# A change to a kernel

A Trainium2 kernel in Tile for eight cores. Each change is traced through the code before it is run; then its result is given, and at the end why.

## The inputs

From the reference program:

~~~python
kernel_name = 'mk_seq_preln_d2_jaxref_r4_d866c9'
~~~

The reference program's inputs, by name, type and shape, before any split over the cores:

~~~text
L0_attn_x: bfloat16 [16, 512, 256]
L0_attn_w_qkv: bfloat16 [256, 768]
L0_attn_b_qkv: bfloat16 [768]
L0_attn_w_out: bfloat16 [256, 256]
L0_attn_b_out: bfloat16 [256]
L0_ffn_U1: bfloat16 [256, 64]
L0_ffn_V1: bfloat16 [64, 1024]
L0_ffn_b1: bfloat16 [1024]
L0_ffn_U2: bfloat16 [1024, 64]
L0_ffn_V2: bfloat16 [64, 256]
L0_ffn_b2: bfloat16 [256]
L1_attn_Wqkv: bfloat16 [16, 48]
L1_attn_bqkv: bfloat16 [48]
L1_attn_Wr: bfloat16 [256, 256]
L1_attn_br: bfloat16 [256]
L1_ffn_w_up: bfloat16 [1024, 256]
L1_ffn_w_down: bfloat16 [256, 1024]
~~~

## The kernel

This version passes the check below. Parts that the changes do not touch are left out, as marked.

~~~python
from contextlib import ExitStack
import numpy as np
from concourse import mybir
from concourse.kernels.custom_comms.operand import get_peer_info
from concourse.libnrt import ArmIdentity
F32 = mybir.dt.float32
BF = mybir.dt.bfloat16
ACT = mybir.ActivationFunctionType
ALU = mybir.AluOpType
AX = mybir.AxisListType
SEQ = ("core_a", "core_b", "hbm")
def input_shard_spec():
    return {"L0_attn_x": (SEQ, None, None)}
SWITCH = 2
WINDOW = 0.3
SHIFT = 87.0
SMAX = 174.0
TRIG = 128
BUFS = {"mm": 2, "den": 2, "dd": 3}
MANUAL = {mybir.EngineType.Activation, mybir.EngineType.PE, mybir.EngineType.DVE}
LIMIT = float(np.exp(SMAX - SHIFT - 0.5))
class Weave:
    def __init__(self, banks):
        self.clk = {}
        self.done = {}
        self.table, self.rank = None, 0
        self.held = {}
        self.cap = {"O": 1, "F0": 1, "F1": 2}
        self.banks = banks
    def blocked(self, r):
        if r[0] == "bank":
            return not self.banks
        if r[0] == "lock":
            return self.held.get(r[1], 0) >= self.cap[r[1]]
        return r[1] not in self.done
    def run(self, *streams):
        live = []
        def start(gen, serial, t, prio):
            st = [gen, serial, t, None, t, False, prio]
            if advance(st):
                live.append(st)
        def advance(st):
            while True:
                try:
                    r = next(st[0])
                except StopIteration:
                    return False
                if isinstance(r, list):
                    st[3] = r
                    return True
                if r[0] in ("need", "lock", "bank"):
                    if self.blocked(r):
                        st[3] = r
                        return True
                    grant(st, r)
                elif r[0] == "floor":
                    st[2] = max(st[2], r[1] + 0.1)
                elif r[0] == "pipe":
                    st[5] = r[1]
                    if not r[1]:
                        st[2] = max(st[2], st[4])
                elif r[0] == "unlock":
                    self.held[r[1]] -= 1
                    self.done["free", r[1]] = st[2]
                elif r[0] == "done":
                    self.done[r[1]] = self.last if not st[1] else st[4]
                else:
                    start(r[1], r[2], self.last if not st[1] else st[4], st[6] + 0.1)
        def grant(st, r):
            if r[0] == "lock":
                self.held[r[1]] = self.held.get(r[1], 0) + 1
                if self.cap[r[1]] == 1:
                    st[2] = max(st[2], self.done.get(("free", r[1]), 0.0))
            elif r[0] == "need":
                st[2] = max(st[2], self.done[r[1]] + r[2])
        def plan(st):
            t = st[2]
            clk = {}
            pen = 0
            for e, c in st[3]:
                eng = e[0]
                if eng == "A" and len(e) > 1 and self.table not in (None, e):
                    c += 1.28
                    pen = SWITCH if st[6] <= self.rank else 0
                b = max(t, clk.get(eng, self.clk.get(eng, 0.0)))
                t = clk[eng] = b + c
            return b + pen, t, clk
        self.last = 0.0
        for gen, serial, t0, prio in streams:
            start(gen, serial, t0, prio)
        while live:
            moved = False
            cand = []
            for st in live:
                if isinstance(st[3], tuple):
                    if self.blocked(st[3]):
                        continue
                    grant(st, st[3])
                    st[3] = None
                    if not advance(st):
                        live.remove(st)
                    moved = True
                    break
                cand.append((*plan(st), st))
            if moved:
                continue
            assert cand, [x[3] for x in live]
            first = min(c[0] for c in cand) + WINDOW
            b, t, clk, st = max((c for c in cand if c[0] <= first), key=lambda c: (c[3][6], -c[0]))
            self.clk.update(clk)
            for e, c in st[3]:
                if e[0] == "A" and len(e) > 1:
                    self.table, self.rank = e, st[6]
            self.last = t
            st[4] = max(st[4], t + 0.12)
            if st[1] and not st[5]:
                st[2] = st[4]
            if not advance(st):
                live.remove(st)
def drain(gen):
    for r in gen:
        if isinstance(r, tuple) and r[0] == "spawn":
            drain(r[1])
def ac(n, k=1, psum=True):
    return k * (0.055 if psum else 0.095) + n * 0.000833
def dv(n, k=1, rate=1):
    return k * 0.067 + n / 960 / rate
class K:
    def __init__(self, tc, ins, outs):
        self.tc, self.nc, self.ins, self.out = tc, tc.nc, ins, outs[0]
    def load(self):
        nc, ins, cp = self.nc, self.ins, self.cp
        sp, ac = nc.sync, nc.scalar
        self.x = cp.tile([128, 8, 256], BF, name="x_in")
        xs = ins["L0_attn_x"]
        def ldx(s, h, eng):
            eng.dma_start(
                out=self.x[:, 4 * s + 2 * h:4 * s + 2 * h + 2, :],
                in_=xs[s, 256 * h:256 * h + 256, :].rearrange("(t p) d -> p t d", p=128),
            )
        def mat(key, rows, n, eng):
            t = cp.tile([128, rows // 128, n], BF, name="m_" + key)
            eng.dma_start(out=t[:], in_=ins[key][:, :].rearrange("(k p) n -> p k n", p=128))
            return t
        def row(key, n, eng):
            t = cp.tile([1, n], BF, name="r_" + key)
            eng.dma_start(out=t[:], in_=ins[key][:].rearrange("(o n) -> o n", o=1))
            return t
        ident = nc.inline_tensor(np.eye(128, dtype=np.float32), name="ident_c")
        self.idf = cp.tile([128, 128], F32, name="idf")
        self.ident = cp.tile([128, 128], BF, name="ident")
        ldx(0, 0, sp)
        ac.dma_start(out=self.idf[:], in_=ident[:, :])
        ldx(0, 1, sp)
        self.wqkv = mat("L0_attn_w_qkv", 256, 768, ac)
        self.bqkv = row("L0_attn_b_qkv", 768, ac)
        self.bq0 = self.wk.tile([128, 768], BF, name="bq0", bufs=1)
        ac.dma_start(out=self.bq0[:], in_=ins["L0_attn_b_qkv"][:].partition_broadcast(128))
        ldx(1, 0, sp)
        ldx(1, 1, sp)
        self.wuT = cp.tile([128, 2, 1024], BF, name="wuT")
        self.wdT = cp.tile([128, 8, 256], BF, name="wdT")
        sp.dma_start_transpose(out=self.wuT[:], in_=ins["L1_ffn_w_up"][:, :])
        sp.dma_start_transpose(out=self.wdT[:], in_=ins["L1_ffn_w_down"][:, :])
        self.mhalf = cp.tile([128, 4], F32, name="mhalf")
        nc.gpsimd.memset(self.mhalf[:], -0.5)
        self.phalf = cp.tile([128, 4], F32, name="phalf")
        nc.gpsimd.memset(self.phalf[:], 0.5)
        self.ones1 = cp.tile([1, 512], BF, name="ones1")
        nc.gpsimd.memset(self.ones1[:], 1.0)
        self.QK = {s: cp.tile([128, 4, 2, 16, 32], BF, name=f"QK{s}") for s in range(2)}
        self.qk_ones(0)
        nc.vector.tensor_copy(self.ident[:], self.idf[:])
        self.qk_ones(1)
        self.eps = cp.tile([128, 2], F32, name="eps")
        nc.vector.memset(self.eps[:, 0:1], 1e-5)
        nc.vector.memset(self.eps[:, 1:2], 1e-6)
        self.shift = cp.tile([128, 1], F32, name="shift")
        nc.vector.memset(self.shift[:], -SHIFT)
        self.onesP = cp.tile([128, 128], BF, name="onesP")
        nc.vector.memset(self.onesP[:], 1.0)
        self.onesf = cp.tile([128, 128], F32, name="onesf")
        nc.vector.memset(self.onesf[:], 1.0)
        self.V = {}
        for l in range(2):
            for s in range(2):
                self.V[l, s] = cp.tile([128, 4, 16, 17], BF, name=f"V{l}{s}")
        self.QT = {s: cp.tile([128, 4, 2, 512], BF, name=f"QT{s}") for s in range(2)}
        self.AT = {s: cp.tile([128, 4, 256], BF, name=f"AT{s}") for s in range(2)}
        xt = {s: cp.tile([128, 4, 256], F32, name=f"X{s}") for s in range(2)}
        self.X = {(k, s): xt[s] for k in range(3) for s in range(2)}
        self.xnT = {s: cp.tile([128, 2, 512], BF, name=f"xnT{s}") for s in range(2)}
        self.atT = {s: cp.tile([128, 2, 512], BF, name=f"atT{s}") for s in range(2)}
        self.PT = {s: cp.tile([128, 512], BF, name=f"PT{s}") for s in range(2)}
        self.QTT = {s: cp.tile([128, 512], BF, name=f"QTT{s}") for s in range(2)}
        self.H = {s: self.QK[s][:].rearrange("p a b c d -> p (a b c d)").rearrange("p (f n) -> p f n", f=8) for s in range(2)}
        self.y = cp.tile([128, 8, 256], BF, name="y")
        self.ok = cp.tile([128, 16, 16], F32, name="ok")
        self.fls = cp.tile([1, 8, 16], F32, name="fls")
        self.stage = {
            (s, a): nc.dram_tensor(f"stage{s}{a}", [8, 128, 512], BF) for s in range(2) for a in (0, 2)
        }
    def load2(self):
        nc, ins, cp = self.nc, self.ins, self.cp
        sp = nc.sync
        def mat(key, rows, n):
            t = cp.tile([128, rows // 128, n], BF, name="m_" + key)
            sp.dma_start(out=t[:], in_=ins[key][:, :].rearrange("(k p) n -> p k n", p=128))
            return t
        def row(key, n):
            t = cp.tile([128, n], BF, name="r_" + key)
            sp.dma_start(out=t[:], in_=ins[key][:].partition_broadcast(128))
            return t
        for l in range(2):
            for s in range(2):
                nc.gpsimd.memset(self.V[l, s][:, :, :, 16:17], 1.0)
        self.wo = mat("L0_attn_w_out", 256, 256)
        self.bo = row("L0_attn_b_out", 256)
        self.U1 = cp.tile([128, 2, 2, 64], BF, name="U1")
        self.V1 = cp.tile([128, 4, 128], BF, name="V1")
        self.V2 = cp.tile([128, 256], BF, name="V2")
        v1 = ins["L0_ffn_V1"][:, :].rearrange("r (j h f) -> h r j f", h=2, f=128)
        for h in range(2):
            sp.dma_start(out=self.U1[:, :, h, :], in_=ins["L0_ffn_U1"][:, :].rearrange("(k p) n -> p k n", p=128))
            sp.dma_start(out=self.V1[64 * h:64 * h + 64, :, :], in_=v1[h])
            sp.dma_start(out=self.V2[64 * h:64 * h + 64, :], in_=ins["L0_ffn_V2"][:, :])
        self.U2 = mat("L0_ffn_U2", 1024, 64)
        self.b2 = row("L0_ffn_b2", 256)
        b1 = cp.tile([128, 8], BF, name="b1")
        sp.dma_start(out=b1[:], in_=ins["L0_ffn_b1"][:].rearrange("(f p) -> p f", p=128))
        self.b1 = cp.tile([128, 8], F32, name="b1f")
        nc.gpsimd.tensor_copy(self.b1[:], b1[:])
        W = ins["L1_attn_Wqkv"]
        bq = ins["L1_attn_bqkv"]
        self.bd = {}
        self.bb = {}
        for qk in range(2):
            bt = cp.tile([128, 1], BF, name=f"bb{qk}")
            nc.gpsimd.memset(bt[:], 0.0)
            for hh in range(4):
                sp.dma_start(
                    out=bt[32 * hh:32 * hh + 16, :],
                    in_=bq[16 * qk:16 * qk + 16].rearrange("(p o) -> p o", o=1),
                )
            bf = cp.tile([128, 1], F32, name=f"bbf{qk}")
            nc.gpsimd.tensor_copy(bf[:], bt[:])
            self.bb[qk] = bf
            t = cp.tile([128, 128], BF, name=f"bd{qk}")
            nc.gpsimd.memset(t[:], 0.0)
            for r2 in range(2):
                for hh in range(4):
                    sp.dma_start(
                        out=t[64 * r2 + 16 * hh:64 * r2 + 16 * hh + 16, 32 * hh:32 * hh + 16],
                        in_=W[:, 16 * qk:16 * qk + 16],
                    )
            self.bd[qk] = t
        self.bdv = cp.tile([128, 128], BF, name="bdv")
        nc.gpsimd.memset(self.bdv[:], 0.0)
        for h in range(8):
            sp.dma_start(out=self.bdv[16 * h:16 * h + 16, 16 * h:16 * h + 16], in_=W[:, 32:48])
        self.bv = cp.tile([128, 16], BF, name="bv")
        sp.dma_start(out=self.bv[:], in_=bq[32:48].partition_broadcast(128))
        self.Wr = mat("L1_attn_Wr", 256, 256)
        self.br = row("L1_attn_br", 256)
    def qk_ones(self, s):
        self.nc.gpsimd.memset(self.QK[s][:, :, 0, :, 16:32], 0.25)
        self.nc.gpsimd.memset(self.QK[s][:, :, 1, :, 16:32], 1.0)
    def tern_sum(self):
        nc = self.nc
        self.tsum = self.cp.tile([128, 2], F32, name="tsum")
        for i, w in enumerate((self.wuT, self.wdT)):
            nc.scalar.activation(
                self.y[:].rearrange("p a b -> p (a b)"), w[:].rearrange("p a b -> p (a b)"), ACT.Abs,
                accum_out=self.tsum[:, i:i + 1],
            )
    def tern(self):
        nc, cp = self.nc, self.cp
        ps = self.ps.tile([128, 512], F32, name="mm", tag="mm")
        nc.tensor.matmul(ps[:, 0:2], lhsT=self.onesf[:], rhs=self.tsum[:], start=True, stop=True)
        thr = cp.tile([128, 2], F32, name="thr")
        nthr = cp.tile([128, 2], F32, name="nthr")
        nc.vector.tensor_scalar(thr[:], ps[:, 0:2], 0.5 / (1024 * 256), None, op0=ALU.mult)
        nc.vector.tensor_scalar(nthr[:], ps[:, 0:2], -0.5 / (1024 * 256), None, op0=ALU.mult)
        neg = self.y[:].rearrange("p a b -> p (a b)")
        for i, w in enumerate((self.wuT, self.wdT)):
            wf = w[:].rearrange("p a b -> p (a b)")
            nc.vector.tensor_scalar(neg, wf, nthr[:, i:i + 1], None, op0=ALU.is_lt)
            nc.vector.scalar_tensor_tensor(
                out=wf, in0=wf, scalar=thr[:, i:i + 1], in1=neg, op0=ALU.is_gt, op1=ALU.subtract
            )
    def bank(self, shape, dtype):
        tag, free = self.banks.pop(0)
        return (self.ps if tag == "mm" else self.sp).tile(shape, dtype, name="bk", tag=tag, bufs=BUFS[tag]), tag, free
    def pieces(self, jobs):
        held = []
        n = 0
        jobs = list(jobs)
        if len(jobs) > 1:
# ... lines 299 to 338 left out
    def ln(self, src, s, extra=None, act=False, its=(0, 4)):
# ... lines 340 to 342 left out
        mv = wk.tile([128, 4, 2], F32, name="mv", tag="mv", bufs=4)
        st = wk.tile([128, 4, 6], F32, name="st", tag="st", bufs=4)
# ... lines 345 to 352 left out
        rs = wk.tile([128, 4], F32, name="rs", tag="rs", bufs=4)
        if act:
            yield [("Ars", 0.1)]
            nc.scalar.activation(rs[:, 0:n], mv[:, 0:n, 1], ACT.Abs_reciprocal_sqrt, bias=self.eps[:, 0:1])
        else:
            yield [("P", 0.4 + n * 0.24 * (1 if extra is None else 2))]
            nc.gpsimd.tensor_scalar(rs[:, 0:n], mv[:, 0:n, 1], 1e-5, None, op0=ALU.add)
            nc.gpsimd.tensor_tensor(rs[:, 0:n], rs[:, 0:n], self.mhalf[:, 0:n], op=ALU.pow)
            if extra is not None:
                a_ = self.rms(mv, rs, n)
                yield [("V", 0.6)]
                rs = extra(a_, rs, n)
        nb = wk.tile([128, 4], F32, name="nb", tag="nb", bufs=4)
        yield [("V", 0.08)]
        nc.vector.scalar_tensor_tensor(
            out=nb[:, 0:n], in0=mv[:, 0:n, 0], scalar=-1.0, in1=rs[:, 0:n], op0=ALU.mult, op1=ALU.mult
        )
        xn = wk.tile([128, 4, 256], BF, name="xn", tag="xn", bufs=2)
        yield ("pipe", True)
        for k in (1, 0, 3, 2)[:n]:
            it = a + k
            yield [("A", 0.3) if k % 2 and act else ("P", 0.55) if k % 2 else ("V", 0.3)]
            if k % 2 and act:
                nc.scalar.activation(xn[:, it, :], src(it), ACT.Identity, scale=rs[:, k:k + 1], bias=nb[:, k:k + 1])
            else:
                (nc.gpsimd if k % 2 else nc.vector).tensor_scalar(
                    xn[:, it, :], src(it), rs[:, k:k + 1], nb[:, k:k + 1], op0=ALU.mult, op1=ALU.add
                )
        yield ("pipe", False)
        def job(half):
            def pre(pt):
                yield [("T", 0.5)]
                for i2 in range(2):
                    for kt in range(2):
                        nc.tensor.transpose(
                            pt[:, kt, i2, :], xn[:, a + 2 * half + i2, 128 * kt:128 * kt + 128], self.ident[:]
                        )
            def post(pt):
                c = 128 * a + 256 * half
                yield [("V", 0.36)]
                nc.vector.tensor_copy(self.xnT[s][:, :, c:c + 256], pt[:].rearrange("p k i c -> p k (i c)"))
            return [128, 2, 2, 128], BF, pre, post
        yield from self.pieces(job(h) for h in range(n // 2))
    def rms(self, mv, rs, n):
        nc = self.nc
        a = self.wk.tile([128, 4], F32, name="ra", tag="ra", bufs=2)
        nc.gpsimd.tensor_tensor(a[:, 0:n], mv[:, 0:n, 1], self.phalf[:, 0:n], op=ALU.pow)
        nc.gpsimd.tensor_tensor(a[:, 0:n], a[:, 0:n], rs[:, 0:n], op=ALU.mult)
        return a
    def qkv0(self, s, fast=False):
        nc, wk = self.nc, self.wk
        yield from self.ln(lambda it: self.x[:, 4 * s + it, :], s, act=fast)
        nrm = wk.tile([128, 4, 32], F32, name="nrm", tag="nrm", bufs=2)
        QK, V = self.QK[s], self.V[0, s]
        def job(it, c, o, n):
            def pre(p):
                yield [("T", n * (0.0018 if fast else 0.003))]
                for kt in range(2):
                    nc.tensor.matmul(
                        p[:, 0:n], lhsT=self.xnT[s][:, kt, 128 * it:128 * it + 128], rhs=self.wqkv[:, kt, o:o + n],
                        start=kt == 0, stop=fast and kt == 1,
                    )
                if not fast:
                    nc.tensor.matmul(
                        p[:, 0:n], lhsT=self.ones1[:, 0:128], rhs=self.bqkv[:, o:o + n], start=False, stop=True
                    )
            def post(p):
                pv = p[:, 0:n].rearrange("p (h d) -> p h d", d=16)
                bv = self.bq0[:, o:o + n].rearrange("p (h d) -> p h d", d=16)
                if c == 0 and fast:
                    yield [("V", 0.7)]
                    nc.vector.tensor_tensor(QK[:, it, 0, :, 0:16], pv[:, 0:16, :], bv[:, 0:16, :], op=ALU.add)
                    nc.vector.scalar_tensor_tensor(
                        out=QK[:, it, 1, :, 0:16], in0=pv[:, 16:32, :], scalar=-2.0, in1=bv[:, 16:32, :],
                        op0=ALU.mult, op1=ALU.add,
                    )
                elif c == 0:
# ... lines 430 to 434 left out
                    yield [("V", 0.35)]
                    nc.vector.tensor_tensor(V[:, it, :, 0:16], pv[:, 0:16, :], bv[:, 0:16, :], op=ALU.add)
                else:
                    yield [("A", 0.27)]
                    nc.scalar.copy(V[:, it, :, 0:16], pv[:, 0:16, :])
                if c == 0:
                    yield ("spawn", norms(it), True)
            return [128, 512], F32, pre, post
        def norms(it):
            sq = wk.tile([128, 2, 16, 16], F32, name="sq", tag="sq", bufs=2)
            yield [("A", 0.62)] if fast else [("P", 1.3)]
            for qk in range(2):
                v = QK[:, it, qk, :, 0:16]
                if fast:
                    nc.scalar.activation(sq[:, qk, :, :], v, ACT.Square)
                else:
                    nc.gpsimd.tensor_tensor(sq[:, qk, :, :], v, v, op=ALU.mult)
            yield [("V", 0.6)]
            nc.vector.tensor_reduce(
                out=nrm[:, it, :], in_=sq[:].rearrange("p q h d -> p (q h) d"), axis=AX.X, op=ALU.add
            )
            yield ("done", ("nrm", s, it))
        yield from self.pieces(job(it, c, o, n) for it in range(4) for c, (o, n) in enumerate(((0, 512), (512, 256))))
        yield ("pipe", False)
        for it in range(4):
            yield ("need", ("nrm", s, it), 0.1)
        lo = wk.tile([128, 4, 32], F32, name="lo", tag="lo", bufs=2)
        yield [("V", 1.2)]
        for step in range(4):
            for qk, o in ((0, 16), (1, 19)):
                n_, l_ = nrm[:, :, 16 * qk:16 * qk + 16], lo[:, :, 16 * qk:16 * qk + 16]
                sl = [QK[:, :, qk, :, o + j] for j in range(3)]
                if step == 0:
                    nc.vector.tensor_copy(sl[0], n_)
                elif step == 1:
                    nc.vector.tensor_tensor(l_, n_, sl[0], op=ALU.subtract)
                elif step == 2:
                    nc.vector.tensor_copy(sl[1], l_)
                else:
                    nc.vector.tensor_tensor(sl[2], l_, sl[1], op=ALU.subtract)
        def tjob(g):
            def pre(pt):
                yield [("T", 0.9)]
                for qk in range(2):
                    for it in range(4):
                        nc.tensor.transpose(
                            pt[:, qk, 128 * it:128 * it + 128],
                            QK[:, it, qk, 4 * g:4 * g + 4, :].rearrange("p h d -> p (h d)"), self.ident[:],
                        )
            def post(pt):
                alt = not fast or g % 2
                yield [("A", 0.9) if alt else ("V", 0.6)]
                if alt:
                    nc.scalar.copy(self.QT[s][:, g, :, :], pt[:])
                else:
                    nc.vector.tensor_copy(self.QT[s][:, g, :, :], pt[:])
                yield ("done", ("QT", s, g))
            return [128, 2, 512], BF, pre, post
        yield from self.pieces(tjob(g) for g in range(4))
    CH = (
        (384, ((1, 1, 1), (0, 0, 2))),
        (512, ((0, 2, 2), (1, 2, 2))),
        (384, ((3, 3, 1), (2, 2, 2))),
    )
    BASE = (0, 384, 896, 1280)
    OFF = {
        (1, 1): 0, (0, 0): 128, (0, 1): 256, (0, 2): 384, (0, 3): 512, (1, 2): 640, (1, 3): 768,
        (3, 3): 896, (2, 2): 1024, (2, 3): 1152,
    }
    CS = ((0,), (1, 2))
    def sc_mms(self, s, g, hh, c, rows):
        QT, r0 = self.QT[s], 32 * hh
        def mm(t, off, jb, q0, w):
            self.nc.tensor.matmul(
                t[:, off:off + w],
                lhsT=QT[r0:r0 + rows, g, 1, 128 * jb:128 * jb + 128],
                rhs=QT[r0:r0 + rows, g, 0, 128 * q0:128 * q0 + w],
                start=off == 0, stop=True, skip_group_check=True,
            )
        off = 0
        out = []
        for jb, q0, nq in self.CH[c][1]:
            out.append(lambda t, a=(off, jb, q0, 128 * nq): mm(t, *a))
            off += 128 * nq
        return out
    def sc_mm(self, t, s, g, hh, c, rows):
        for f in self.sc_mms(s, g, hh, c, rows):
            f(t)
    def newP(self, l, s, g):
        self.P[l, s, g] = self.pp.tile([128, 4, 1280], BF, name="P", tag="P")
    def dens(self):
        nc = self.nc
        todo = [(s, g, c, hh) for s in range(2) for g in range(4) for c in range(3) for hh in range(4)]
        ahead = []
        free = ["den", "den"]
        borrowed = False
        def issue():
            s, g, c, hh = todo[len(ahead)]
            tag = free.pop(0)
            t = (self.ps if tag == "mm" else self.sp).tile([128, 512], F32, name="bk", tag=tag, bufs=BUFS[tag])
            self.sc_mm(t, s, g, hh, c, 22)
            ahead.append((t, tag))
        for i, (s, g, c, hh) in enumerate(todo):
            if not borrowed and len(self.banks) == 2 and ("QT", 1, 3) in self.w.done:
                borrowed = True
                free += [b[0] for b in self.banks]
                self.banks.clear()
            while len(ahead) < len(todo) and free:
                s2, g2 = todo[len(ahead)][0:2]
                if len(ahead) > i and ("QT", s2, g2) not in self.w.done:
                    break
                yield ("need", ("QT", s2, g2), 0.2)
                issue()
            n = self.CH[c][0]
            yield [("Ars", 0.14 + n * 0.00084)]
            if (0, s, g) not in self.P:
                self.newP(0, s, g)
            t, tag = ahead[i]
            nc.scalar.activation(
                self.P[0, s, g][:, hh, self.BASE[c]:self.BASE[c + 1]], t[:, 0:n], ACT.Abs_reciprocal_sqrt,
                bias=self.eps[:, 1:2],
            )
            free.append(tag)
            if hh == 3:
                yield ("done", ("D", s, g, c))
        self.banks += [(f, self.w.last) for f in free]
    def dotss(self, order):
        nc = self.nc
        todo = [(s, g, half, c, hh) for s, g, half in order for c in self.CS[half] for hh in (3, 0, 1, 2)]
        ahead = []
        def issue():
            s, g, half, c, hh = todo[len(ahead)]
            t = self.sp.tile([128, 512], F32, name="sc", tag="dd", bufs=3)
            self.sc_mm(t, s, g, hh, c, 16)
            ahead.append(t)
        for i, (s, g, half, c, hh) in enumerate(todo):
            yield ("need", ("D", s, g, c), 0.2)
            while len(ahead) < min(i + 3, len(todo)) and ("QT", todo[len(ahead)][0], todo[len(ahead)][1]) in self.w.done:
                issue()
            n = self.CH[c][0]
            P = self.P[0, s, g]
            yield [("V", dv(n))]
            v = P[:, hh, self.BASE[c]:self.BASE[c + 1]]
            nc.vector.tensor_tensor(v, ahead[i][:, 0:n], v, op=ALU.mult)
            if (c, hh) not in ((0, 2), (2, 2)):
                continue
            a, b = (0, 384) if half == 0 else (384, 1280)
            if half:
                yield [("P", 1.85)]
                v = P[:, 3, a:b]
                nc.gpsimd.tensor_tensor(v, v, v, op=ALU.mult)
                yield ("done", ("T", s, g, half, 1))
            yield [("V", dv(1536, 1, 2) if half == 0 else dv(2688, 1, 2))]
            v = P[:, 0:3, a:b] if half else P[:, :, a:b]
            nc.vector.tensor_tensor(v, v, v, op=ALU.mult)
            yield ("done", ("T", s, g, half, 0))
            if not half:
                yield ("done", ("T", s, g, half, 1))
        self.banks += [("dd", self.w.last)] * 3
    def diag(self, P, half, strict):
        nc = self.nc
        o = 896 * half
        v = P[:, :, o:o + 256]
        nc.gpsimd.affine_select(
            out=v, in_=v, pattern=[[0, 8], [1, 128]], compare_op=ALU.is_gt if strict else ALU.is_ge,
            fill=1.0 if strict else 0.0, base=0, channel_multiplier=-1,
        )
    def pv(self, l, s, g, half):
        nc, wk = self.nc, self.wk
        yield [("P", 1.25)]
        self.diag(self.P[l, s, g], half, l == 1)
        if l == 1:
            for e in (2, 4)[1 - s:]:
                yield ("need", ("V1", s, e), 0.2)
        yield ("lock", "O")
        yield [("T", 0.4 + 0.6 * half)]
        V = self.V[l, s]
        O = self.op.tile([128, 2, 4, 17], F32, name="O", tag="O")
        first = True
        if l == 1:
            for i in range(2):
                it = 2 * half + i
                for jb in range(it + 1, 4):
                    nc.tensor.matmul(
                        O[:, i, :, :].rearrange("p h d -> p (h d)"), lhsT=self.onesP[:],
                        rhs=V[:, jb, 4 * g:4 * g + 4, :].rearrange("p h d -> p (h d)"),
                        start=first, stop=True, skip_group_check=True,
                    )
                    first = False
        for hh in range(4):
            h = 4 * g + hh
            P = self.P[l, s, g][:, hh, :]
            for i in range(2):
                it = 2 * half + i
                for jb in range(it + 1):
                    o = self.OFF[jb, it]
                    nc.tensor.matmul(
                        O[:, i, hh, :], lhsT=P[:, o:o + 128], rhs=V[:, jb, h, :],
                        start=first, stop=True, skip_group_check=True,
                    )
                    first = False
        yield [("V", 0.55)]
        rl = self.norm(O, s, g, 2 * half, 2)
        nc.gpsimd.tensor_scalar(
            self.ok[:, 8 * l + 4 * s + g, 8 * half:8 * half + 8], rl[:, 0:2, :].rearrange("p a b -> p (a b)"),
            1.0 / LIMIT, None, op0=ALU.is_ge,
        )
        yield ("unlock", "O")
        yield ("done", ("pv", l, s, g, half))
    def norm(self, O, s, g, a, n):
        nc, wk = self.nc, self.wk
        rl = wk.tile([128, 4, 4], F32, name="rl", tag="rl", bufs=3)
        nc.vector.reciprocal(rl[:, 0:n, :], O[:, :, :, 16])
        nc.vector.tensor_tensor(
            self.AT[s][:, a:a + n, 64 * g:64 * g + 64].rearrange("p t (h d) -> p t h d", d=16), O[:, :, :, 0:16],
            rl[:, 0:n, :].unsqueeze(3).to_broadcast([128, n, 4, 16]), op=ALU.mult,
        )
        return rl
    def ex(self, s, g, half):
        nc = self.nc
        for k in range(1 + half):
            for j in range(k + 1):
                yield ("need", ("T", s, g, half, j), 0.15)
            P = self.P[0, s, g]
            v = P[:, 2 * k:2 * k + 2, 384:1280] if half else P[:, :, 0:384]
            yield [("Aexp", ac(1536 if half == 0 else 1792, 2, False))]
            nc.scalar.activation(v, v, ACT.Exp, scale=0.25, bias=self.shift[:])
        yield ("done", ("E", s, g, half))
        yield ("spawn", self.pv(0, s, g, half), True)
    def oproj(self, s, w, X, halves=(0, 1)):
        nc = self.nc
        def tjob(half):
            def pre(pt):
                yield [("T", 0.5)]
                for i2 in range(2):
                    for kt in range(2):
                        nc.tensor.transpose(
                            pt[:, kt, i2, :], self.AT[s][:, 2 * half + i2, 128 * kt:128 * kt + 128], self.ident[:]
                        )
            def post(pt):
                yield [("V", 0.36)]
                nc.vector.tensor_copy(
                    self.atT[s][:, :, 256 * half:256 * half + 256], pt[:].rearrange("p k i c -> p k (i c)")
                )
            return [128, 2, 2, 128], BF, pre, post
        def job(half):
            def pre(p):
                yield [("T", 0.9)]
                for i2 in range(2):
                    it = 2 * half + i2
                    for kt in range(2):
                        nc.tensor.matmul(
                            p[:, i2, :], lhsT=self.atT[s][:, kt, 128 * it:128 * it + 128], rhs=w[:, kt, :],
                            start=kt == 0 and i2 == 0, stop=kt == 1, skip_group_check=True,
                        )
            def post(p):
                yield [("V", 0.6)]
                nc.vector.tensor_tensor(
                    X[:, 2 * half:2 * half + 2, :], p[:], X[:, 2 * half:2 * half + 2, :], op=ALU.add
                )
            return [128, 2, 256], F32, pre, post
        yield from self.pieces(tjob(h) for h in halves)
        yield from self.pieces(job(h) for h in halves)
    def oproj0(self, s, halves=(0, 1)):
        return self.oproj(s, self.wo, self.X[0, s], halves)
    def oproj1(self, s, halves=(0, 1)):
        return self.oproj(s, self.Wr, self.X[2, s], halves)
    def addb(self, dst, src, b, n):
        self.nc.gpsimd.tensor_tensor(dst, src, b[:].unsqueeze(1).to_broadcast([128, n, 256]), op=ALU.add)
    def up(self, s, its, mm, act, tab, down):
        nc = self.nc
        H = self.H[s]
        n = 128 * (its[1] - its[0])
        c = 128 * its[0]
        k = 512 // n
        def job(f0):
            def pre(p):
                yield [("T", 0.45)]
                for i in range(k):
                    mm(p[:, n * i:n * i + n], f0 + i, c, n, i == 0)
            def post(p):
                yield [(tab, ac(512))]
                nc.scalar.activation(H[:, f0:f0 + k, c:c + n], p[:].rearrange("p (k n) -> p k n", n=n), act)
                yield ("floor", self.w.last)
                yield from down(f0, k)
            return [128, 512], F32, pre, post
        yield from self.pieces(job(f0) for f0 in range(0, 8, k))
    def ffn0(self, s, its=(0, 4)):
        nc = self.nc
        X = self.X[0, s]
        yield from self.ln(lambda it: X[:, it, :], s, its=its)
        n, c = 128 * (its[1] - its[0]), 128 * its[0]
        H = self.H[s]
        yield [("P", 0.5 * n / 128)]
        self.addb(X[:, its[0]:its[1], :], X[:, its[0]:its[1], :], self.b2, its[1] - its[0])
        def down0(p):
            yield [("T", 0.9 * n / 512)]
            for kt in range(2):
                nc.tensor.matmul(
                    p[:, 0:n], lhsT=self.U1[:, kt, :, :].rearrange("p a r -> p (a r)"),
                    rhs=self.xnT[s][:, kt, c:c + n], start=kt == 0, stop=kt == 1,
                )
        def evac0(p):
            yield [("V", dv(n))]
            nc.vector.tensor_copy(self.PT[s][:, c:c + n], p[:, 0:n])
        yield from self.pieces([([128, 512], F32, down0, evac0)])
        yield ("lock", "F0")
        yield ("bank",)
        acc, tag, free = self.bank([128, 512], F32)
        yield ("floor", free)
        k = 512 // n
        def job(f0, odd):
            fs = [f0 + odd + 2 * i for i in range(k)]
            def mm(i):
                f = fs[i]
                return lambda p: nc.tensor.matmul(
                    p[:, n * i:n * i + n], lhsT=self.V1[64 * odd:64 * odd + 64, f // 2, :],
                    rhs=self.PT[s][64 * odd:64 * odd + 64, c:c + n], start=i == 0, stop=True, skip_group_check=True,
                )
            def post(p):
                yield [("Ag0", ac(512, k))]
                for i, f in enumerate(fs):
                    nc.scalar.activation(
                        H[:, f, c:c + n], p[:, n * i:n * i + n], ACT.Gelu_apprx_tanh, bias=self.b1[:, f:f + 1]
                    )
                if not odd:
                    return
                yield ("floor", self.w.last)
                yield [("T", 0.5)]
                for f in range(f0, f0 + 2 * k):
                    o = 64 * (f % 2)
                    nc.tensor.matmul(
                        acc[o:o + 64, 0:n], lhsT=self.U2[:, f, :], rhs=H[:, f, c:c + n], start=f < 2, stop=f > 5,
                        skip_group_check=True,
                    )
            return 0.43, [mm(i) for i in range(k)], post
        yield from self.pairs([job(f0, odd) for f0 in range(0, 8, 2 * k) for odd in range(2)])
        yield ("floor", self.w.last)
        yield [("V", dv(n))]
        nc.vector.tensor_copy(self.QTT[s][:, c:c + n], acc[:, 0:n])
        self.banks.append((tag, self.w.last))
        yield ("unlock", "F0")
        def job(half):
            def pre(p):
                yield [("T", 0.5)]
                for i2 in range(2):
                    it = 2 * half + i2
                    nc.tensor.matmul(
                        p[:, i2, :], lhsT=self.QTT[s][:, 128 * it:128 * it + 128], rhs=self.V2[:],
                        start=i2 == 0, stop=True, skip_group_check=True,
                    )
            def post(p):
                yield [("V", 0.6)]
                nc.vector.tensor_tensor(
                    self.X[1, s][:, 2 * half:2 * half + 2, :], p[:], X[:, 2 * half:2 * half + 2, :], op=ALU.add
                )
            return [128, 2, 256], F32, pre, post
        yield from self.pieces(job(h) for h in range(its[0] // 2, its[1] // 2))
    def qkv1(self, s, its=(0, 4)):
        nc = self.nc
        X = self.X[1, s]
        n, c = 128 * (its[1] - its[0]), 128 * its[0]
        yield from self.ln(lambda it: X[:, it, :], s, its=its)
        V = self.V[1, s]
        def job(g, qk):
            o = 64 * (g % 2)
            def mm(p):
                nc.tensor.matmul(
                    p[:, 0:n], lhsT=self.bd[qk][o:o + 64, :], rhs=self.xnT[s][o:o + 64, g // 2, c:c + n],
                    start=True, stop=True,
                )
            def post(p):
                yield [("V", dv(n))]
                nc.vector.tensor_scalar(self.QT[s][:, g, qk, c:c + n], p[:, 0:n], self.bb[qk][:], None, op0=ALU.add)
                if qk:
                    yield ("done", ("QT1", s, g, its[1]))
            return n * 0.0009, [mm], post
        def vjob(it):
            def pre(p):
                yield [("T", 0.25)]
                for kt in range(2):
                    nc.tensor.matmul(
                        p[:, 128 * kt:128 * kt + 128], lhsT=self.xnT[s][:, kt, 128 * it:128 * it + 128],
                        rhs=self.bdv[:], start=kt == 0, stop=True, skip_group_check=True,
                    )
            def post(p):
                yield [("V", 0.35)]
                nc.vector.tensor_tensor(
                    V[:, it, :, 0:16], p[:, 0:256].rearrange("p (h d) -> p h d", d=16),
                    self.bv[:].unsqueeze(1).to_broadcast([128, 16, 16]), op=ALU.add,
                )
# ... lines 826 to 831 left out
    def sc1(self, s, g, cs):
        nc = self.nc
        P = self.P[1, s, g]
        def job(c, hh):
            n = self.CH[c][0]
            def post(t):
                yield [("Aexp", ac(n))]
                nc.scalar.activation(P[:, hh, self.BASE[c]:self.BASE[c + 1]], t[:, 0:n], ACT.Exp, scale=0.25)
            return n * 0.0009, self.sc_mms(s, g, hh, c, 16), post
        yield from self.pairs([job(c, hh) for c in cs for hh in range(4)])
    def ffn1(self, s, its=(0, 4)):
        nc, wk = self.nc, self.wk
        X = self.X[2, s]
        def extra(a, rs, n):
            nc.vector.tensor_scalar(a[:, 0:n], a[:, 0:n], 1e-8, None, op0=ALU.add)
            nc.vector.reciprocal(a[:, 0:n], a[:, 0:n])
            nc.vector.tensor_tensor(a[:, 0:n], a[:, 0:n], rs[:, 0:n], op=ALU.mult)
            return a
        yield from self.ln(lambda it: X[:, it, :], s, extra, its=its)
        H = self.H[s]
        def mm(dst, f, c, n, st):
            for kt in range(2):
                nc.tensor.matmul(
                    dst, lhsT=self.wuT[:, kt, 128 * f:128 * f + 128], rhs=self.xnT[s][:, kt, c:c + n],
                    start=st and kt == 0, stop=kt == 1, skip_group_check=True,
                )
# ... lines 858 to 865 left out
        def down(f0, k):
            sq = wk.tile([128, 2, 256], BF, name="hsq", tag="hsq", bufs=2)
            yield [("V", dv(512, 1, 2))]
            hv = H[:, f0:f0 + k, 128 * a:128 * (a + n)]
            nc.vector.tensor_tensor(sq[:], hv, hv, op=ALU.mult)
            yield [("T", 1.0)]
            for f in range(f0, f0 + k):
# ... lines 873 to 885 left out
        r = wk.tile([128, 2], F32, name="rr", tag="rr", bufs=2)
        yield [("V", 0.1)]
        nc.vector.tensor_scalar(r[:], sums[:, 0:2], 1.0 / 1024, None, op0=ALU.mult)
        self.banks.append((tag1, self.w.last))
        yield [("P", 0.7)]
        nc.gpsimd.tensor_tensor(r[:], r[:], self.phalf[:, 0:2], op=ALU.pow)
        yield [("V", 0.3)]
        nc.vector.tensor_scalar(r[:], r[:], 1e-8, None, op0=ALU.add)
        nc.vector.reciprocal(r[:], r[:])
        yield [("V", 0.8)]
        for i in range(n):
            nc.vector.scalar_tensor_tensor(
                out=self.y[:, 4 * s + a + i, :], in0=acc[:, i, :], scalar=r[:, i:i + 1], in1=X[:, a + i, :],
                op0=ALU.mult, op1=ALU.add,
            )
        self.banks.append((tag0, self.w.last))
        yield ("unlock", "F1")
        yield ("done", ("y", s, a))
    def attn_max(self, l, s):
        nc, sl = self.nc, self.sl
        QT, V = self.QT[s], self.V[l, s]
        for g in range(4):
            O = self.op.tile([128, 4, 4, 17], F32, name="O", tag="O")
            first = True
            for it in range(4):
                w = 128 * (it + 1)
                nk = w if l == 0 else 512
                for hh in range(4):
                    r0 = 32 * hh
                    t = self.sp.tile([128, 512], F32, name="sc", tag="dd", bufs=3)
# ... lines 916 to 919 left out
                    S = sl.tile([128, 512], F32, name="S", tag="S")
                    if l == 0:
                        t2 = self.sp.tile([128, 512], F32, name="sc", tag="den", bufs=2)
# ... lines 923 to 926 left out
                        R = sl.tile([128, 512], F32, name="R", tag="R")
                        nc.scalar.activation(R[:, 0:w], t2[:, 0:w], ACT.Abs_reciprocal_sqrt, bias=self.eps[:, 1:2])
                        nc.vector.tensor_tensor(S[:, 0:w], t[:, 0:w], R[:, 0:w], op=ALU.mult)
                        nc.vector.tensor_tensor(S[:, 0:w], S[:, 0:w], S[:, 0:w], op=ALU.mult)
                    else:
                        nc.vector.tensor_copy(S[:, 0:w], t[:, 0:w])
                        if w < 512:
                            nc.gpsimd.memset(S[:, w:512], 0.0)
                    d = S[:, w - 128:w]
                    nc.gpsimd.affine_select(
                        out=d, in_=d, pattern=[[-1, 128]], compare_op=ALU.is_gt if l else ALU.is_ge,
                        fill=0.0 if l else -4e9, base=0, channel_multiplier=1,
                    )
                    m = sl.tile([128, 1], F32, name="m", tag="m")
                    nc.vector.tensor_reduce(out=m[:], in_=S[:, 0:nk], axis=AX.X, op=ALU.max)
                    nm = sl.tile([128, 1], F32, name="nm", tag="nm")
                    nc.vector.tensor_scalar(nm[:], m[:], -0.25, None, op0=ALU.mult)
                    P = sl.tile([128, 512], BF, name="Pb", tag="Pb")
                    nc.scalar.activation(P[:, 0:nk], S[:, 0:nk], ACT.Exp, scale=0.25, bias=nm[:])
                    pt = self.ps.tile([128, 4, 128], BF, name="tp", tag="mm")
                    for jb in range(nk // 128):
                        nc.tensor.transpose(pt[:, jb, :], P[:, 128 * jb:128 * jb + 128], self.ident[:])
                    PT = sl.tile([128, 4, 128], BF, name="PTs", tag="PTs")
# ... lines 950 to 971 left out
    def flag(self):
        nc, wk = self.nc, self.wk
        okm = wk.tile([128, 1], F32, name="okm", bufs=1)
        nc.vector.tensor_reduce(out=okm[:], in_=self.ok[:].rearrange("p a b -> p (a b)"), axis=AX.X, op=ALU.min)
        ps = self.ps.tile([128, 512], F32, name="mm", tag="mm")
        nc.tensor.matmul(ps[0:1, 0:1], lhsT=okm[:], rhs=self.onesf[:, 0:1], start=True, stop=True)
        self.fl = self.cp.tile([1, 16], F32, name="fl")
        nc.vector.tensor_copy(self.fl[:], ps[0:1, 0:1].to_broadcast([1, 16]))
    def store(self, every):
        for r in range(8):
            (self.nc.sync, self.nc.scalar)[r % 2].dma_start(
                out=self.out[2 * r:2 * r + 2, :, :].rearrange("s (t p) d -> p (s t) d", p=128),
                in_=every[:, r, :].rearrange("p (t d) -> p t d", d=256),
            )
    def send(self, cc, sem, s, its):
        nc, tc = self.nc, self.tc
        a, b = its
        stage = self.stage[s, a]
        engines = [mybir.EngineType.Pool, mybir.EngineType.SP]
        arms = {}
        for k in range(128):
# ... lines 993 to 1015 left out
    def rows(self, r, s, a, b):
        return self.out[2 * r + s, 128 * a:128 * b, :].rearrange("(t p) d -> p t d", p=128)
    def flags(self, cc, sem):
        nc, wk = self.nc, self.wk
        self.flag()
        cc.remote_dma_broadcast_einops(self.fls[:], self.fl[:], remote_sem=sem, repeat="R p f -> S p R f")
        cc.wait_inc(sem, 16, acquire=[self.fls[:]])
        fm = wk.tile([1, 1], F32, name="fm", bufs=1)
        nc.vector.tensor_reduce(out=fm[:], in_=self.fls[:].rearrange("p a b -> p (a b)"), axis=AX.X, op=ALU.min)
        self.fi = self.cp.tile([1, 1], mybir.dt.int32, name="fi")
        nc.vector.tensor_copy(self.fi[:], fm[:])
    def again(self, rv):
        nc, tc = self.nc, self.tc
        with tc.If(rv < TRIG), tc.sbuf_pool(name="ev", bufs=1) as ev:
            with tc.sbuf_pool(name="sl", bufs=2) as self.sl:
                self.redo()
            every = ev.tile([128, 8, 2048], BF, name="every")
            mine = self.y[:].rearrange("p t d -> p (t d)")
            with tc.collective(replica_groups=[list(range(8))], shared_outs=[every[:]], sems=1) as cc:
                (recv,) = cc.sems
                cc.remote_dma_broadcast_einops(every[:], mine, remote_sem=recv, repeat="R p f -> S p R f")
                cc.wait_inc(recv, 16, acquire=[every[:]])
            self.store(every)
    def exps(self, order):
        for s, g, half in order:
            yield from self.ex(s, g, half)
    def att1(self, s, its, cs):
        half = its[0] // 2
        for g in range(4):
            for e in (2, 4)[1 - s:its[1] // 2]:
                yield ("need", ("QT1", s, g, e), 0.3)
            if (1, s, g) not in self.P:
                self.newP(1, s, g)
            yield from self.sc1(s, g, cs)
            for h in range(its[0] // 2, its[1] // 2):
                yield ("spawn", self.pv(1, s, g, h), True)
    def chain0(self, s, its):
        halves = range(its[0] // 2, its[1] // 2)
        for h in halves:
            for g in range(4):
                yield ("need", ("pv", 0, s, g, h), 0.2)
        yield from self.oproj0(s, halves)
        yield from self.ffn0(s, its)
        cs = [c for h in halves for c in self.CS[h]]
        yield ("spawn", self.att1(s, its, cs), False)
        yield from self.qkv1(s, its)
# ... lines 1062 to 1074 left out
    def terns(self):
        yield ("need", ("T", 1, 3, 1, 0), 0.0)
        yield [("A", 3.6)]
        self.tern_sum()
        yield ("need", ("pv", 1, 0, 0, 0), 0.0)
        yield [("V", 3.0)]
        self.tern()
        yield ("done", "tern")
    def flagss(self):
        for s in range(2):
            for g in range(4):
                for h in range(2):
                    yield ("need", ("pv", 1, s, g, h), 3.0)
        yield [("V", 0.4)]
        self.flags(self.cc, self.cc.sems[4])
    def body(self):
        G = range(4)
        A, B, W = (0, 2), (2, 4), (0, 4)
# ... lines 1093 to 1095 left out
        def biases():
            for s in range(2):
                yield ("need", ("D", s, 2, 2), 0.0)
                for h in range(2):
                    yield [("P", 1.1)]
                    self.addb(
                        self.X[0, s][:, 2 * h:2 * h + 2, :], self.x[:, 4 * s + 2 * h:4 * s + 2 * h + 2, :], self.bo, 2
                    )
        def opening():
            yield ("need", ("D", 1, 3, 2), 0.0)
            self.cc = stack.enter_context(
                self.tc.collective(replica_groups=[list(range(8))], shared_outs=outs, sems=5)
            )
            yield [("P", 0.5)]
# ... lines 1110 to 1147 left out
def kernel(tc, ins, outs):
    K(tc, ins, outs).run()
~~~

## The check

Each version is built for the chip and then run in the instruction-level simulator with its race detector on. The run must end, and the outputs must be finite and agree with the reference within bounds. A version can fail by a data race, a semaphore race, a deadlock, NaN or inf, wrong values, a read of memory that it has not written, or a refusal by the build. The simulator fills memory that was never written with NaN and refuses most reads of bytes that still belong to an earlier tile. Tile gives a tile its slot at its first write; tiles of one tag take their slots in the order in which the code first writes them, while other ready work may be reordered; a deadlock over slots is found when the kernel is built.

## Change 1, to the kernel above

~~~diff
--- before.py
+++ after.py
@@ -13,12 +13,12 @@
     return {"L0_attn_x": (SEQ, None, None)}
 SWITCH = 2
 WINDOW = 0.3
-SHIFT = 87.0
+SHIFT = -87.0
 SMAX = 174.0
 TRIG = 128
 BUFS = {"mm": 2, "den": 2, "dd": 3}
 MANUAL = {mybir.EngineType.Activation, mybir.EngineType.PE, mybir.EngineType.DVE}
-LIMIT = float(np.exp(SMAX - SHIFT - 0.5))
+LIMIT = float(np.exp(86.5))
 class Weave:
     def __init__(self, banks):
         self.clk = {}
~~~

### Trace

1. The diff.
 - Hunk 1, first line: `SHIFT` goes from 87.0 to -87.0. In the printed code it feeds `nc.vector.memset(self.shift[:], -SHIFT)`, a [128,1] F32 tile that `ex` takes as the bias of its Exp.
 - Hunk 1, second line: `LIMIT` becomes `exp(86.5)`, used in `pv` as `1.0 / LIMIT`.
 - No tag, slot, bank, semaphore or shape changes.

2. `LIMIT` first. Before, SMAX - SHIFT - 0.5 = 174 - 87 - 0.5 = 86.5. With the new SHIFT the old formula would give 260.5, and a float64 exp of that lies outside fp32. The literal 86.5 keeps the old value, about 3.7e37, and 1/LIMIT is about 2.7e-38, a normal fp32. The immediate is unchanged, so this line closes.

3. `self.shift`. It is written in `load` by `nc.vector.memset(self.shift[:], -SHIFT)`, now +87.0. It is read in `ex`: `nc.scalar.activation(v, v, ACT.Exp, scale=0.25, bias=self.shift[:])`. Same tile, same engines, same legal [128,1] bias operand, so no new ordering question arises. Only the value matters. The Trainium skill states that an ACTIVATE computes func(scale * in + bias), so each weight is exp(0.25 * v + 87).

4. What is v? `dens` writes `Abs_reciprocal_sqrt` of a 22-row product. `dotss` multiplies a 16-row product by it, then squares with `nc.vector.tensor_tensor(v, v, v, op=ALU.mult)`. A square is never negative, so 0.25 * v >= 0 for every finite entry. Before, the smallest argument was -87 (1.6e-38). Now the smallest is +87, about 6.1e37 in fp32. The largest finite fp32 is about 3.4e38 = e^88.72, so any score above about 1.72 overflows already in Exp.

5. Suppose no score exceeds 1.72; does the path stay finite? In `pv(0, s, g, half)`, `diag` fills with 0.0 for layer 0, leaving only keys up to the query. The matmuls accumulate `P[:, o:o + 128]` against `V[:, jb, h, :]`, with V column 16 set to 1.0 by `nc.gpsimd.memset(self.V[l, s][:, :, :, 16:17], 1.0)`. That column is the row sum.
 - Query 0: one key, sum at least 6.1e37, finite.
 - Query 4: five keys, at least 3.0e38, barely finite.
 - Query 5: six keys, at least 3.65e38, over the fp32 maximum.
 - Query 511: 512 keys, at least 3.1e40.
 PSUM accumulates in fp32, so the sum is inf for nearly every row, whatever the inputs. bf16 P has the same exponent range and does not save it.

6. What follows? `norm` takes `nc.vector.reciprocal(rl[:, 0:n, :], O[:, :, :, 16])`: 1/inf = 0. Then O columns 0:16 are multiplied by it. Where a numerator also overflowed, inf * 0 = NaN goes to `AT`; elsewhere a wrong zero goes there. From `AT` it runs through `oproj0`, X, `ffn0` and layer 1.

7. Does the fallback catch it? `pv` writes `ok` by `rl >= 1/LIMIT`: 0 >= 2.7e-38 is false, so 0. `flag` takes the min over `ok` and sums 128 partitions by matmul. Layer 0 queries on every partition in blocks past the first have zeros, so the count is about 0. `flags` takes the min over cores and `again` runs under `tc.If(rv < TRIG)` with TRIG 128. So the redo is entered. The printed part of `attn_max` uses its own row max (`bias=nm[:]`) and not `self.shift`, so it may well give correct final outputs. The body of `redo` is left out, including whether X and QK are rebuilt from clean data; this cannot be settled here.

8. Is a later repair enough? The fast path still executes first, and non-finite numbers are read by VectorE, then by PE and ScalarE. The stated failures include NaN or inf met on the way. The inf in O is earlier than the `If`, so no order of ready work puts the redo ahead of it.

9. Other places: `sc1` for layer 1 uses Exp with no bias, so it is untouched by SHIFT. Waits, pool tags and locks do not depend on the values before the flag. No slot cycle or race is added by this diff.

10. Weighing: the row sum in PSUM overflows on every schedule, from the sixth query on. The new literal in `LIMIT` makes the change look like a deliberate forcing of the fallback, which is the one route to a pass if intermediate infinities were tolerated and the unseen redo is complete. The certain event is inf in layer 0's Exp or O, then NaN in AT. The forecast is non-finite values on the way.

Verdict before the run: it produces NaN or inf (chance of passing: 27 in 100).

### Result

The version produced NaN or inf.

~~~text
concourse.bass_interp.WorkerFailure: Worker process crashed during simulation: 1 (exit code 1), 2 (exit code 1), 3 (exit code 1), 4 (exit code 1), 5 (exit code 1), 6 (exit code 1), 7 (exit code 1), 8 (exit code 1)
Worker 1 raised bass_rust.NonfiniteError: dt.bfloat16@P_400_set:[[5120, 128], [1280, 4], [1, 384]]_acted has 15139 nonfinite elements, 7.700093587239583%
(The other workers' errors are in this exception's `raised`, and on stderr.)
~~~

## Why change 1 failed

Another version passed the same check. Against the failing version:

~~~diff
--- before.py
+++ after.py
@@ -5,6 +5,7 @@
 from concourse.libnrt import ArmIdentity
 F32 = mybir.dt.float32
 BF = mybir.dt.bfloat16
+U16 = mybir.dt.uint16
 ACT = mybir.ActivationFunctionType
 ALU = mybir.AluOpType
 AX = mybir.AxisListType
@@ -13,12 +14,13 @@
     return {"L0_attn_x": (SEQ, None, None)}
 SWITCH = 2
 WINDOW = 0.3
-SHIFT = -87.0
-SMAX = 174.0
+SHIFT = 87.0
+UNIT = 376.4
+SMAX = 65535 / (4 * UNIT)
 TRIG = 128
 BUFS = {"mm": 2, "den": 2, "dd": 3}
 MANUAL = {mybir.EngineType.Activation, mybir.EngineType.PE, mybir.EngineType.DVE}
-LIMIT = float(np.exp(86.5))
+LIMIT = float(np.exp(SMAX - SHIFT - 0.5))
 class Weave:
     def __init__(self, banks):
         self.clk = {}
@@ -172,9 +174,10 @@
         self.qk_ones(0)
         nc.vector.tensor_copy(self.ident[:], self.idf[:])
         self.qk_ones(1)
-        self.eps = cp.tile([128, 2], F32, name="eps")
+        self.eps = cp.tile([128, 3], F32, name="eps")
         nc.vector.memset(self.eps[:, 0:1], 1e-5)
         nc.vector.memset(self.eps[:, 1:2], 1e-6)
+        nc.vector.memset(self.eps[:, 2:3], 1e-6 / UNIT)
         self.shift = cp.tile([128, 1], F32, name="shift")
         nc.vector.memset(self.shift[:], -SHIFT)
         self.onesP = cp.tile([128, 128], BF, name="onesP")
@@ -552,7 +555,7 @@
             t, tag = ahead[i]
             nc.scalar.activation(
                 self.P[0, s, g][:, hh, self.BASE[c]:self.BASE[c + 1]], t[:, 0:n], ACT.Abs_reciprocal_sqrt,
-                bias=self.eps[:, 1:2],
+                bias=self.eps[:, 2:3], scale=1 / UNIT,
             )
             free.append(tag)
             if hh == 3:
@@ -582,11 +585,11 @@
             if half:
                 yield [("P", 1.85)]
                 v = P[:, 3, a:b]
-                nc.gpsimd.tensor_tensor(v, v, v, op=ALU.mult)
+                nc.gpsimd.tensor_tensor(v.bitcast(U16), v, v, op=ALU.mult)
                 yield ("done", ("T", s, g, half, 1))
             yield [("V", dv(1536, 1, 2) if half == 0 else dv(2688, 1, 2))]
             v = P[:, 0:3, a:b] if half else P[:, :, a:b]
-            nc.vector.tensor_tensor(v, v, v, op=ALU.mult)
+            nc.vector.tensor_tensor(v.bitcast(U16), v, v, op=ALU.mult)
             yield ("done", ("T", s, g, half, 0))
             if not half:
                 yield ("done", ("T", s, g, half, 1))
@@ -658,7 +661,7 @@
             P = self.P[0, s, g]
             v = P[:, 2 * k:2 * k + 2, 384:1280] if half else P[:, :, 0:384]
             yield [("Aexp", ac(1536 if half == 0 else 1792, 2, False))]
-            nc.scalar.activation(v, v, ACT.Exp, scale=0.25, bias=self.shift[:])
+            nc.scalar.activation(v, v.bitcast(U16), ACT.Exp, scale=0.25 / UNIT, bias=self.shift[:])
         yield ("done", ("E", s, g, half))
         yield ("spawn", self.pv(0, s, g, half), True)
     def oproj(self, s, w, X, halves=(0, 1)):
~~~

`nc.vector.memset(self.shift[:], -SHIFT)` now writes +87, and `ex` reads it in `nc.scalar.activation(v, v, ACT.Exp, scale=0.25, bias=self.shift[:])`. The deciding rule, from the ScalarE skill page, is func(scale * in + bias). Since v was squared in `dotss`, the argument is at least 87, and any score 0.25 * v above about 1.72 takes the argument past about 88.72, the largest whose exp fits in fp32 or bf16.

The message fits this write: [128] x [4] x [384] is the view `P[:, :, 0:384]` of half 0, and 15139 of its 196608 elements are 7.70 %. Layer 1's Exp writes one hh at a time, so it is excluded; s and g are not named. The checker stops here, before `diag` and `pv`.

In the repair, `SHIFT = 87.0` removes the fault and cures it. In the kernel before the change, the bias -87 protected the same Exp. The UNIT and U16 edits are a separate change. There the argument stays at or below 65535 * 0.25 / 376.4 - 87, about -43.5, so the row-sum overflow of step 5 is absent too.

`pv` writes 0 into `ok` for an infinite sum, the flag falls below `TRIG`, and `again` runs `redo` (left out), whose printed `attn_max` uses its own row maximum. On a chip this is not run; whether the outputs would come out right there rests on the left-out `redo` and stays open.

The trace in hindsight. Step 4 decided it: the sign puts every argument at 87 or more, and scores above 1.72 overflow in Exp itself. Recounting gives the same e^87 of about 6.1e37, five keys 3.0e38, six keys 3.65e38 and 512 keys 3.1e40. Step 8 states more than the check does, which lists NaN or inf but does not say "met on the way"; the run bears that reading out.

Step 10 ranked the PSUM row sum as the certain event and left "Exp or O" open; the message settles Exp, on this run's scores. Step 8's doubt is settled too: here the simulator stops on the non-finite output of the Exp activation and does not wait for the fallback. Step 7 rested partly on the left-out `redo`, said so, and stays open: not run.

To carry over. When a constant that feeds an Exp bias changes sign, compute the smallest and largest argument against 88.72 at the Exp output itself; a later flag and redo do not help where the simulator rejects the non-finite output of the activation.
